# A change to a kernel

A Trainium2 kernel in raw Bass for eight cores. Each change is traced through the code before it is run; then its result is given, and at the end why.

## The inputs

The reference program's inputs, by name, type and shape, before any split over the cores:

~~~text
x: float32 [8, 512, 256]
ctx_1024: float32 [8, 1024, 256]
mask_BxSxS2_if1: int32 [8, 512, 1024]
L0_xattn_w_q: float32 [256, 256]
L0_xattn_b_q: float32 [256]
L0_xattn_w_k: float32 [256, 256]
L0_xattn_b_k: float32 [256]
L0_xattn_w_v: float32 [256, 256]
L0_xattn_b_v: float32 [256]
L0_xattn_w_o: float32 [256, 256]
L0_xattn_b_o: float32 [256]
L0_ffn_w_gate: float32 [704, 256]
L0_ffn_w_up: float32 [704, 256]
L0_ffn_w_down: float32 [256, 704]
~~~

## The kernel

This version passes the check below. Parts that the changes do not touch are left out, as marked.

~~~python
import numpy as np
def build(nc, io):
    from concourse import mybir
    from contextlib import ExitStack
    f32, bf16, i32 = mybir.dt.float32, mybir.dt.bfloat16, mybir.dt.int32
    ALU, ACT, AX = mybir.AluOpType, mybir.ActivationFunctionType, mybir.AxisListType
# ... lines 7 to 13 stand in the diff
    HM = P // DK
    MT = H // HM
# ... lines 16 to 21 stand in the diff
    SETS = G * KT
    RING = 6
    NPROB = 3
    BLK = 16
    I = io["w_gate_up"].shape[1] // DC // 2
    IK = io["w_down"].shape[1] // D
    IP = IK * P
    FINE = ((0, 256), (256, 256), (512, I - 512))
    WIDE = ((0, I // 2), (I // 2, I // 2))
# ... lines 31 to 35 left out
    UNIT = 1.5 * 2.0 ** 22
    QSTEPS = 9
    UNTIE = 1.0 - 2.0 ** -22
    WPIECE = 704
    NWP = DC * 2 * I // WPIECE
# ... lines 41 to 48 stand in the diff
    TAIL = [(("gu", 1, 0), (4, 5)), (("op", 2), (AHEAD[2],)), (("op", 3), (AHEAD[3],)), (("gu", 1, 1), (0, 1)),
            (("th", 0, 0), (7,)), (("th", 0, 1), (6,)), (("th", 0, 2), (7,)), (("dn", 0), (6,)), (("tq", 2), (2,)), (("tq", 3), (3,)),
# ... lines 51 to 60 stand in the diff
    ABS = [st[1:] for st in BY_ACT if st[0] == "abs"]
    FIRST = [st for t in sorted(EARLY) for st in EARLY[t]]
    REDO = [st for t in range(TT) for st in [("op", t), ("tq", t)] + [("gu", t, ch) for ch in range(len(FINE))] + [("th", t, 0), ("th", t, 1), ("dn", t)]]
    F_STEPS = [(0,) + st for st in FIRST] + [(0,) + st for st, _ in TAIL] + [(1,) + st for st in REDO]
    FI = {st: k for k, st in enumerate(F_STEPS)}
# ... lines 66 to 81 left out
    with ExitStack() as ctx:
        def sb(name, shape, dt=f32):
            return ctx.enter_context(nc.sbuf_tensor(name, shape, dt))
        def pb(name, shape, dt=f32):
            return ctx.enter_context(nc.psum_tensor(name, shape, dt))
        def sem(name):
            return ctx.enter_context(nc.semaphore(name))
        ident, ones8, ones = sb("ident", [P, P]), sb("ones8", [HM, P]), sb("ones", [P, 1])
        neghalf, warm = sb("neghalf", [P, 1]), sb("warm", [P, 512], bf16)
# ... lines 91 to 105 stand in the diff
        pk, pq = sb("pk", [HM, MT, 2]), sb("pq", [HM, HALVES, MT])
        bound, diag = sb("bound", [HM, HALVES, MT]), sb("diag", [HM, HALVES, MT, HM])
        bsh = sb("bsh", [P, HALVES, MT, 2])
        v_aug = sb("v_aug", [P, KT, H, DK + 1])
# ... lines 110 to 116 stand in the diff
        g_v = mask_in[:, 0:2, :].rearrange("p t s -> p (t s)").bitcast(f32).rearrange("p (k e) -> p k e", k=KT)
        x2, xq = sb("x2", [P, TT, D]), sb("xq", [P, TT, D])
        y = xn
        hid, qm, xm = sb("hid", [P, TT, IP]), sb("qm", [P, 2, DPIECE]), sb("xm", [P, TH, D])
# ... lines 121 to 126 stand in the diff
        wsc, wrs = (sb(n, [P, (DC * 2 * I + IK * D) // BLK]) for n in ("wsc", "wrs"))
        score = pb("score", [P, RING, 512])
        o_ps, bankM = pb("o_ps", [P, 512]), pb("bankM", [P, 512])
        def f_bank_of(k, n=0):
# ... lines 131 to 138 stand in the diff
        id0, id_ready, head_cut, head_ready, neg_ready, vones_ready, ones_ready, warm_ready, fac_ready, pad_ready = (
            sem(n) for n in ("id0", "id_ready", "head_cut", "head_ready", "neg_ready", "vones_ready",
                             "ones_ready", "warm_ready", "fac_ready", "pad_ready"))
        mv_ready, eps_added, rstd_ready, xn_ready = (sem(n) for n in ("mv_ready", "eps_added", "rstd_ready", "xn_ready"))
        xt_filled, xt_kept = sem("xt_filled"), sem("xt_kept")
        k_filled, k_kept, k_squared = sem("k_filled"), sem("k_kept"), sem("k_squared")
        q_filled, q_squared, q1_squared, qz_ready = (sem(n) for n in ("q_filled", "q_squared", "q1_squared", "qz_ready"))
        k1_filled, k1_kept, k1_squared, xt1_kept = sem("k1_filled"), sem("k1_kept"), sem("k1_squared"), sem("xt1_kept")
        n_filled, n_taken, diag_ready, b_filled, b_ready = (sem(n) for n in ("n_filled", "n_taken", "diag_ready", "b_filled", "b_ready"))
# ... lines 148 to 159 stand in the diff
        y_added, y_stored, y_again, dve_chain, passed = sem("y_added"), sem("y_stored"), sem("y_again"), sem("dve_chain"), sem("passed")
        block = ctx.enter_context(nc.Block())
        def f_freed(eng, k):
            gu = F_STEPS[k][1] == "gu"
            eng.wait_ge(f_taken if gu else f_copied, sum((st[1] == "gu") == gu for st in F_STEPS[:k + 1]))
        def piece(k):
            if k < NWP:
                n, lo, raw, dst = WPIECE, k * WPIECE, wgu_raw, wguT[:].rearrange("p c n -> p (c n)")
# ... lines 168 to 176 left out
        def v_bank(kt):
            whole = o_ps[:] if kt < 2 else score[:, 5, :] if kt < 4 else bankM[:]
            return whole[:, D * (kt % 2):D * (kt % 2 + 1)]
# ... lines 180 to 186 left out
            return eng.value_load(flag_word[0:1, 0:1], min_val=0, max_val=1)
        @block.sync
# ... lines 189 to 198 stand in the diff
                load(wgu_raw[:, cols], io["w_gate_up"][:, cols], wgu_loaded[u])
            load(xres[:, 2:4, :], io["x"][:, 2:4, :], x_loaded[1])
# ... lines 201 to 226 left out
        def _(pool):
# ... lines 228 to 242 left out
            def inv_std(var, out, added, ready, n):
                nc.gpsimd.tensor_scalar(out, var, EPS, None, ALU.add).then_inc(added, 1)
                pool.wait_ge(added, n + 1)
                nc.gpsimd.tensor_tensor(out, out, neghalf[:].to_broadcast([P, out.shape[1]]), ALU.pow).then_inc(ready, 1)
            def scale_weight(k):
                b, nb, raw, _ = piece(k)
                pool.wait_ge(w_rounded, k + 1)
                nc.gpsimd.tensor_tensor(blocks_of(raw), blocks_of(raw), each(wsc[:, b:b + nb]), ALU.mult).then_inc(w_scaled, 1)
# ... lines 251 to 266 stand in the diff
            scale_weight(1)
            pool.wait_ge(xn_ready, TT)
            pool.wait_ge(bo_loaded, 16)
            for t in range(TT):
                nc.gpsimd.tensor_tensor(xres[:, t, :], xres[:, t, :], bo[:], ALU.add).then_inc(xres_ready, 1)
# ... lines 272 to 305 left out
            add_residual(2)
        @block.scalar
# ... lines 308 to 320 stand in the diff
                wide = len(F_BANKS[k]) == 2
                if wide:
                    act.wait_ge(gate_filled, WIDES.index(st) + 1)
# ... lines 324 to 331 stand in the diff
                elif kind == "tq":
                    nc.scalar.copy(xqT[:, t], bank[:, 0:D].rearrange("p (c s) -> p c s", c=DC)).then_inc(f_copied, 1)
                elif kind == "gu":
                    o, n = pieces(st[0], t)[st[3]]
                    if wide:
                        ins = nc.scalar.activation(hid[:, t, o:o + n], bank[:, 0:n], ACT.Silu)
                    else:
                        ins = nc.scalar.activation(hid[:, t, o:o + n], bank[:, 0:n], ACT.Tanh, scale=0.5)
                    ins.then_inc(f_tanh, 1)
# ... lines 341 to 367 stand in the diff
                hf, m = divmod(g, MT)
                act.wait_ge(qk_done, t + 1)
# ... lines 370 to 373 left out
                u = 2 * (s % (RING // 2))
                nc.scalar.activation(prob[:, t % NPROB, 2 * p:2 * p + 2, :], score[:, u:u + 2, :], ACT.Exp, scale=SCALE,
# ... lines 376 to 387 stand in the diff
            with act.If(flag > 0):
                for r in range(H * TT):
                    alone(act, g_shifted, r + 1)
                    nc.scalar.activation(g_prob, g_prob, ACT.Exp, bias=g_max[:, 1:2], scale=SCALE,
                                         accum_out=g_den[:, 0:1]).then_inc(g_exp, 1)
# ... lines 393 to 398 left out
        def _(dve):
            count = [0]
            rounded_to = [0] * (NWP + 2)
            def link(ins):
                count[0] += 1
                ins.then_inc(dve_chain, 1)
                dve.wait_ge(dve_chain, count[0])
            def round_stage(k, v, sc, rs, m, pre):
                if k == 0:
                    return nc.vector.tensor_reduce(sc, blocks_of(v), AX.X, ALU.max, apply_absolute_value=True)
                if k == 1:
                    return nc.vector.tensor_scalar(sc, sc, pre[0], 1e-12, ALU.mult, ALU.max)
                if k == 2:
                    return nc.vector.reciprocal(rs, sc)
                if k == 3:
                    return nc.vector.scalar_tensor_tensor(blocks_of(v), blocks_of(v), pre[1], each(rs), ALU.mult, ALU.mult)
                if k == 4:
                    return nc.vector.tensor_scalar(m.bitcast(i32), v.bitcast(i32), 0x7F800000, None, ALU.bitwise_and)
                if k == 5:
                    return nc.vector.tensor_scalar(m, m, 1.0, MAGIC, ALU.max, ALU.mult)
                if k == 6:
                    return nc.vector.tensor_tensor(v, v, m, ALU.add)
                if k == 7:
                    return nc.vector.tensor_tensor(v, v, m, ALU.subtract)
                return nc.vector.tensor_tensor(blocks_of(v), blocks_of(v), each(sc), ALU.mult)
# ... lines 424 to 458 left out
            def moments(u):
                dve.wait_ge(x_loaded[u], 16)
                for t in (2 * u, 2 * u + 1):
                    ins = nc.vector.bn_stats(stat[:, t, :], xres[:, t, :])
                link(ins)
                for t in (2 * u, 2 * u + 1):
                    ins = nc.vector.bn_aggr(mv[:, t, :], stat[:, t, :])
                ins.then_inc(mv_ready, 1)
            def scaled(u):
                dve.wait_ge(mv_ready, u + 1)
                dve.wait_ge(rstd_ready, u + 1)
                for t in (2 * u, 2 * u + 1):
                    nc.vector.tensor_scalar(xn[:, t, :], xres[:, t, :], mv[:, t, 0:1], rstd[:, t:t + 1],
                                            ALU.subtract, ALU.mult).then_inc(xn_ready, 1)
# ... lines 473 to 485 stand in the diff
                nc.vector.scalar_tensor_tensor(qz[:, m, hf], src, bq[:, m:m + 1], pm[:].unsqueeze(2).to_broadcast([P, PAR, SH]),
                                               ALU.add, ALU.mult).then_inc(qz_ready, 1)
            def square_q1(m):
                dve.wait_ge(qz_ready, 2 + m + 1)
                link(nc.vector.tensor_tensor(qsq[:, 1, m, :], qz[:, m, 1, 0, :], qz[:, m, 1, 1, :], ALU.add))
                nc.vector.tensor_tensor(qsq[:, 1, m, :], qsq[:, 1, m, :], qsq[:, 1, m, :], ALU.mult).then_inc(q1_squared, 1)
            def peak_k(n, m, half, bank):
                dve.wait_ge(n_filled, n)
                nc.vector.tensor_reduce(pk[:, m, half:half + 1], bank[0:HM, :], AX.X, ALU.max).then_inc(n_taken, 1)
            def peak_q(n, hf, bank):
                dve.wait_ge(n_filled, n)
                nc.vector.tensor_reduce(pq[:, hf, :], bank[0:HM, :].rearrange("p (m q) -> p m q", m=MT), AX.X, ALU.max).then_inc(n_taken, 1)
# ... lines 498 to 506 left out
            def shifts(n, hf, ms, bank):
                dve.wait_ge(b_filled, n)
                src = bank[:, 0:HM * len(ms)].rearrange("p (e h) -> p e h", h=4)
                nc.vector.tensor_reduce(bsh[:, hf, ms[0]:ms[-1] + 1, :].rearrange("p m e -> p (m e)"), src, AX.X, ALU.min).then_inc(b_ready, 1)
            def keep_v(kt):
                if kt == 0:
                    dve.wait_ge(bv_loaded, 16)
                    dve.wait_ge(vones_ready, 1)
                dve.wait_ge(v_filled, (2, 2, 4, 4)[kt] if kt < 4 else kt + 1)
                bank = v_bank(kt)
# ... lines 517 to 527 stand in the diff
            def flag_out():
                dve.wait_ge(fl_filled, 1)
                link(nc.vector.tensor_scalar(flag_word[:, 0:1], bankM[0:1, 0:1], 0.5, None, ALU.is_gt))
                nc.vector.tensor_copy(flag_word[:, 1:2], flag_word[:, 0:1]).then_inc(flag_ready, 1)
            def o_step(g):
                hf, m = divmod(g, MT)
# ... lines 534 to 538 left out
                link(nc.vector.tensor_tensor(oc[:].rearrange("p (c a d) -> p a c d", a=PAR, d=DK),
                                             oT[:].rearrange("p (a c r) -> p a c r", a=PAR, r=32)[:, :, :, 0:DK],
                                             oden[:].rearrange("p (a c) -> p a c", a=PAR).unsqueeze(3).to_broadcast([P, PAR, SH // 32, DK]),
                                             ALU.mult))
# ... lines 543 to 569 stand in the diff
                                             apply_absolute_value=True))
                dve.wait_ge(rscale_ready, u + 1)
# ... lines 572 to 592 left out
            def hidden(t, ch, again=0):
# ... lines 594 to 601 left out
                else:
                    link(nc.vector.scalar_tensor_tensor(hg, hg, 1.0, bank[:, 0:n], ALU.add, ALU.mult))
                    nc.vector.scalar_tensor_tensor(hg, hg, 0.5, bank[:, n:2 * n], ALU.mult, ALU.mult).then_inc(f_taken, 1)
            def hidden_again(t):
                b0 = D // BLK
                tiles = []
                for ch, (lo, n) in enumerate(FINE):
                    f_freed(dve, FI[(1, "gu", t, ch)])
                    hi = lo + n
# ... lines 611 to 643 stand in the diff
                done = [0]
# ... lines 645 to 698 left out
            nc.vector.memset(ones8[:], 1.0).then_inc(ones_ready, 1)
# ... lines 700 to 727 stand in the diff
            weight((0, 1), 3, 4)
# ... lines 729 to 768 left out
            o_step(2)
# ... lines 770 to 806 stand in the diff
        @block.tensor
# ... lines 808 to 816 stand in the diff
                    for t in range(TH):
                        pe.wait_ge(xn_ready, TH * hf + t + 1)
                        ins = nc.tensor.transpose(bank[:, SH * c + P * t:SH * c + P * (t + 1)], xn[:, TH * hf + t, c * P:(c + 1) * P], ident[:])
                ins.then_inc(xt_filled, 1)
# ... lines 821 to 831 stand in the diff
            def bounds(n, hf, ms, bank):
                pe.wait_ge(diag_ready, n)
                mm(bank[:, 0:HM * len(ms)], ones8[:], diag[:, hf, ms[0]:ms[-1] + 1, :].rearrange("p m h -> p (m h)")).then_inc(b_filled, 1)
            def qk(t):
# ... lines 836 to 853 stand in the diff
                             qz[rows, m, hf].rearrange("p a q -> p (a q)"))
                ins.then_inc(qk_done, 1)
            def pv(t):
                g, kt = divmod(t, KT)
                hf, m = divmod(g, MT)
# ... lines 859 to 868 left out
            def f_step(st):
# ... lines 870 to 879 left out
                        pe.wait_ge(o_free, G)
# ... lines 881 to 894 stand in the diff
                        ins = nc.tensor.transpose(bank[:, j * P:(j + 1) * P], xq[:, t, j * P:(j + 1) * P], ident[:])
# ... lines 896 to 971 left out
            def side(t, slot):
# ... lines 973 to 989 stand in the diff
                        pe.wait_ge(flagcol_ready, 1)
# ... lines 991 to 997 stand in the diff
                    bounds(2, 0, (1,), bankM)
# ... lines 999 to 1016 left out
                        f_step((0,) + st)
# ... lines 1018 to 1049 stand in the diff
                    qk(t)
                    side(t, 0)
# ... lines 1052 to 1068 left out
def chunked(w):
    k, n = w.shape
    return np.ascontiguousarray(w.reshape(k // 128, 128, n).transpose(1, 0, 2))
def laid_out(i):
# ... lines 1073 to 1076 left out
    shared = {"w_gate_up": blocks(gate_up), "w_down": blocks(filled)}
    for n in "vo":
# ... lines 1079 to 1085 stand in the diff
    for c in range(i["x"].shape[0]):
# ... lines 1087 to 1093 stand in the diff
    import concourse.bacc as bacc
    from concourse import mybir
# ... lines 1096 to 1098 left out
    io = {name: nc.dram_tensor(name, a.shape, mybir.dt.from_np(a.dtype), kind="ExternalInput").ap()
# ... lines 1100 to 1104 left out
~~~

## The check

Each version is built for the chip and then run in the instruction-level simulator with its race detector on. The run must end, and the outputs must be finite and agree with the reference within bounds. A version can fail by a data race, a semaphore race, a deadlock, NaN or inf, wrong values, a read of memory that it has not written, or a refusal by the build. The simulator fills memory that was never written with NaN and refuses most reads of bytes that still belong to an earlier tile.

## Change 1, to the kernel above

~~~diff
--- before.py
+++ after.py
@@ -7,7 +7,7 @@
     P = 128
     TT, D = io["x"].shape[1:]
     S = TT * P
-    S2 = io["ctx"].shape[3] * 2
+    S2 = io["ctx"].shape[3] * io["ctx"].shape[1]
     H, DK = 16, 16
     KT = S2 // P
     DC = D // P
@@ -16,6 +16,7 @@
     PAR = 2
     GH = P // 32
     HALVES = 2
+    QUARTERS = 4
     TH = TT // HALVES
     SH = S // HALVES
     G = HALVES * MT
@@ -41,8 +42,9 @@
     DPIECE = IK * D // 2
     WARM = 16
     BANKM = 7
-    EARLY = {17: [("op", 0)], 18: [("op", 1)], 21: [("tq", 0)], 22: [("tq", 1)], 25: [("gu", 0, 0)], 27: [("gu", 0, 1)], 29: [("gu", 0, 2)]}
+    EARLY = {17: [("op", 0)], 18: [("op", 1)], 22: [("tq", 0)], 23: [("tq", 1)], 25: [("gu", 0, 0)], 27: [("gu", 0, 1)], 29: [("gu", 0, 2)]}
     FLAG_AT = 24
+    LOOKS = {8: 0, 10: 1, 17: 2, 18: 3}
     AHEAD = {2: 2, 3: 3}
     def pieces(again, t):
         return FINE if again or t == 0 else WIDE
@@ -51,10 +53,10 @@
             (("gu", 2, 0), (4, 5)), (("gu", 2, 1), (0, 1)), (("gu", 3, 0), (2, 3)), (("th", 1, 0), (7,)), (("th", 1, 1), (6,)),
             (("dn", 1), (4,)), (("gu", 3, 1), (6, 7)), (("th", 2, 0), (5,)), (("th", 2, 1), (0,)), (("dn", 2), (1,)),
             (("th", 3, 0), (2,)), (("th", 3, 1), (3,)), (("dn", 3), (4,))]
-    BY_ACT = [("abs", 0, 2), ("gu", 1, 0), ("op", 2), ("op", 3), ("gu", 1, 1), ("th", 0, 0), ("th", 0, 1), ("th", 0, 2),
-              ("absx", 2), ("absx", 3), ("dn", 0), ("tq", 2), ("tq", 3), ("abs", 1, 0), ("abs", 1, 1), ("gu", 2, 0), ("gu", 2, 1), ("abs", 2, 0),
-              ("gu", 3, 0), ("th", 1, 0), ("th", 1, 1), ("abs", 2, 1), ("dn", 1), ("gu", 3, 1), ("abs", 3, 0), ("th", 2, 0), ("th", 2, 1),
-              ("abs", 3, 1), ("dn", 2), ("th", 3, 0), ("th", 3, 1), ("dn", 3)]
+    BY_ACT = [("gu", 1, 0), ("less", 2), ("op", 2), ("less", 3), ("op", 3), ("gu", 1, 1), ("th", 0, 0), ("th", 0, 1), ("th", 0, 2),
+              ("absx", 2), ("absx", 3), ("dn", 0), ("tq", 2), ("tq", 3), ("abs", 1, 0, 2), ("gu", 2, 0), ("gu", 2, 1),
+              ("gu", 3, 0), ("th", 1, 0), ("th", 1, 1), ("abs", 2, 0, 2), ("abs", 3, 0, 1), ("dn", 1), ("gu", 3, 1), ("th", 2, 0), ("th", 2, 1),
+              ("abs", 3, 1, 2), ("dn", 2), ("th", 3, 0), ("th", 3, 1), ("dn", 3)]
     BY_POOL = [(0, 0), (0, 1), (0, 2), (1, 0), (1, 1), (2, 0), (2, 1), (3, 0)]
     BY_DVE = [(3, 1)]
     ADDED = [0, 1, 2]
@@ -91,15 +93,14 @@
         primed = sb("primed", [P, 1])
         headsum, pm = sb("headsum", [P, HM], bf16), sb("pm", [P, PAR])
         bv, bo = sb("bv", [P, D]), sb("bo", [P, D])
-        wk_in, wq_in = sb("wk_in", [P, DC * D + MT]), sb("wq_in", [P, DC * D + MT])
-        wkT, wqT = (w[:, 0:DC * D].rearrange("p (c n) -> p c n", c=DC) for w in (wk_in, wq_in))
-        bk, bq = wk_in[:, DC * D:DC * D + MT], wq_in[:, DC * D:DC * D + MT]
+        wk_in, wq_in = sb("wk_in", [P, MT, DC * P + 1]), sb("wq_in", [P, MT, DC * P + 1])
+        bk, bq = wk_in[:, :, DC * P], wq_in[:, :, DC * P]
         wvT, woT = sb("wvT", [P, DC, D]), sb("woT", [P, DC, D])
         wgu_raw, wguT = sb("wgu_raw", [P, DC * 2 * I]), sb("wguT", [P, DC, 2 * I])
         wd_raw, wdT = sb("wd_raw", [P, IK * D]), sb("wdT", [P, IK, D])
         xres, xn = sb("xres", [P, TT, D]), sb("xn", [P, TT, D])
         stat, mv, rstd = sb("stat", [P, TT, 6]), sb("mv", [P, TT, 2]), sb("rstd", [P, TT])
-        xT, cT = sb("xT", [P, HALVES, DC, SH]), sb("cT", [P, 2, DC, 512])
+        xT, cT = sb("xT", [P, HALVES, DC, SH]), sb("cT", [P, QUARTERS, DC, S2 // QUARTERS])
         kT = sb("kT", [P, MT, S2])
         qz = sb("qz", [P, MT, HALVES, PAR, SH])
         ksq, qsq = sb("ksq", [P, MT, S2], bf16), sb("qsq", [P, HALVES, MT, SH], bf16)
@@ -110,7 +111,7 @@
         prob = sb("prob", [P, NPROB, GH, 512])
         oT, oden, oc = sb("oT", [P, 512]), sb("oden", [P, 16]), sb("oc", [P, SH])
         on = sb("on", [P, MT, S])
-        mask_in, lows = sb("mask_in", [P, TT, S2], i32), sb("lows", [P, S2], i32)
+        mask_in, zeros = sb("mask_in", [P, TT, S2], i32), sb("zeros", [P, TT])
         flags, flagcol, flag_word = sb("flags", [P, 4]), sb("flagcol", [P, 1]), sb("flag_word", [1, 2], i32)
         g_mask, g_keep, g_prob, g_probT = (prob[:, k // 2, 2 * (k % 2):2 * (k % 2) + 2, :].rearrange("p a s -> p (a s)") for k in range(4))
         g_max, g_den = sb("g_max", [P, 2]), sb("g_den", [P, 2])
@@ -121,6 +122,7 @@
         fm, fx = sb("fm", [P, 2, IP], bf16), sb("fx", [P, TH, D], bf16)
         hqT, xqT = sb("hqT", [P, TT, IK, P]), sb("xqT", [P, TT, DC, P])
         stat2, mv2 = sb("stat2", [P, TT, 6]), sb("mv2", [P, TT, 2])
+        negmean = sb("negmean", [P, TT])
         rstd2, rscale, rfac = sb("rstd2", [P, TT]), sb("rscale", [P, TT, 2]), sb("rfac", [P, 2])
         g_var, g_std, g_tmp = sb("g_var", [P, 1]), sb("g_std", [P, 1]), sb("g_tmp", [P, 1])
         qsc, qrs = sb("qsc", [P, TT, (D + I) // BLK]), sb("qrs", [P, TT, (D + I) // BLK])
@@ -131,8 +133,9 @@
             u = F_BANKS[k][n]
             return score[:, u, :] if u < RING else (o_ps, bankM)[u - RING][:]
         x_loaded = [sem(f"x_loaded{u}") for u in range(HALVES)]
-        ctx_loaded = [sem(f"ctx_loaded{u}") for u in range(2)]
-        wk_loaded, wq_loaded, wv_loaded, wo_loaded, wd_loaded = (sem(f"w_{n}_loaded") for n in ("k", "q", "v", "o", "d"))
+        ctx_loaded = [sem(f"ctx_loaded{u}") for u in range(3)]
+        wk_loaded = [sem(f"w_k_loaded{m}") for m in range(MT)]
+        wq_loaded, wv_loaded, wo_loaded, wd_loaded = (sem(f"w_{n}_loaded") for n in ("q", "v", "o", "d"))
         bv_loaded, bo_loaded = (sem(f"b_{n}_loaded") for n in ("v", "o"))
         wgu_loaded = [sem(f"w_gu_loaded{u}") for u in range(2)]
         mask_loaded = [sem(f"mask_loaded{u}") for u in range(2)]
@@ -148,12 +151,12 @@
         v_filled, v_taken = sem("v_filled"), sem("v_taken")
         qk_done, exp_done, pv_done, o_free, o_norm = (sem(n) for n in ("qk_done", "exp_done", "pv_done", "o_free", "o_norm"))
         wgu_ready, wd_ready, w_rounded, w_scaled = (sem(n) for n in ("wgu_ready", "wd_ready", "w_rounded", "w_scaled"))
-        mask_seen, lows_ready, flagcol_ready, fl_filled, flag_ready = (sem(n) for n in ("mask_seen", "lows_ready", "flagcol_ready", "fl_filled", "flag_ready"))
+        mask_seen, flagcol_ready, fl_filled, flag_ready = (sem(n) for n in ("mask_seen", "flagcol_ready", "fl_filled", "flag_ready"))
         g_loaded, g_score, g_free, g_shifted, g_exp, g_scaled, g_turned, g_copied, g_out, g_kept, dve_g, g_root, g_rooted = (
             sem("g_" + n) for n in ("loaded", "score", "free", "shifted", "exp", "scaled", "turned", "copied", "out", "kept", "dve",
                                     "root", "rooted"))
-        f_filled, gate_filled, f_copied, f_taken, f_tanh, xres_ready, mv2_ready, xc_taken = (
-            sem(n) for n in ("f_filled", "gate_filled", "f_copied", "f_taken", "f_tanh", "xres_ready", "mv2_ready", "xc_taken"))
+        f_filled, gate_filled, f_copied, f_taken, f_tanh, xres_ready, mv2_ready, neg_made, xc_ready = (
+            sem(n) for n in ("f_filled", "gate_filled", "f_copied", "f_taken", "f_tanh", "xres_ready", "mv2_ready", "neg_made", "xc_ready"))
         eps2_added, rstd2_ready, rscale_ready, xq_ready, hq_ready = (
             sem(n) for n in ("eps2_added", "rstd2_ready", "rscale_ready", "xq_ready", "hq_ready"))
         h_scaled, h_abs, h_rounded, hq_made, x_scaled, x_abs = (sem(n) for n in ("h_scaled", "h_abs", "h_rounded", "hq_made", "x_scaled", "x_abs"))
@@ -189,10 +192,8 @@
         def _(sp):
             def load(dst, src, s):
                 sp.dma_start(dst, src).then_inc(s, 16)
-            load(cT[:, 0], io["ctx"][:, 0], ctx_loaded[0])
-            load(wvT[:], io["w_v"], wv_loaded)
-            sp.wait_ge(ctx_loaded[0], 16)
-            load(cT[:, 1], io["ctx"][:, 1], ctx_loaded[1])
+            for u, (lo, hi) in enumerate(((0, 1), (1, 2), (2, QUARTERS))):
+                load(cT[:, lo:hi], io["ctx"][:, lo:hi], ctx_loaded[u])
             load(bv[:], io["b_v"].partition_broadcast(P), bv_loaded)
             for u in range(2):
                 cols = slice(DC * I * u, DC * I * (u + 1))
@@ -251,16 +252,6 @@
             pool.wait_ge(neg_ready, 1)
             pool.wait_ge(mv_ready, 1)
             inv_std(mv[:, 0:2, 1], rstd[:, 0:2], eps_added, rstd_ready, 0)
-            for u in range(2):
-                pool.wait_ge(mask_loaded[u], 16)
-                nc.gpsimd.tensor_tensor(mask_in[:, 2 * u, :], mask_in[:, 2 * u, :], mask_in[:, 2 * u + 1, :], ALU.mult).then_inc(mask_seen, 1)
-            pool.wait_ge(mask_seen, 2)
-            nc.gpsimd.tensor_tensor(lows[:], mask_in[:, 0, :], mask_in[:, 2, :], ALU.mult).then_inc(mask_seen, 1)
-            n = S2
-            while n > 256:
-                n //= 2
-                pool.wait_ge(mask_seen, 3 + (S2 // (2 * n)).bit_length() - 1)
-                nc.gpsimd.tensor_tensor(lows[:, 0:n], lows[:, 0:n], lows[:, n:2 * n], ALU.mult).then_inc(mask_seen if n > 256 else lows_ready, 1)
             pool.wait_ge(mv_ready, 2)
             inv_std(mv[:, 2:4, 1], rstd[:, 2:4], eps_added, rstd_ready, 1)
             scale_weight(0)
@@ -308,13 +299,23 @@
         def _(act):
             def load(dst, src, s):
                 act.dma_start(dst, src).then_inc(s, 16)
-            load(wk_in[:], io["w_k"], wk_loaded)
+            for m in range(MT):
+                load(wk_in[:, m], io["w_k"][:, m], wk_loaded[m])
+            load(wvT[:], io["w_v"], wv_loaded)
             load(xres[:, 0:2, :], io["x"][:, 0:2, :], x_loaded[0])
             load(wq_in[:], io["w_q"], wq_loaded)
             act.wait_ge(ones_ready, 1)
             nc.scalar.activation(primed[:], ones[:], ACT.Exp)
-            def square_k(lo, src):
-                nc.scalar.activation(ksq[:, 0, lo:lo + src.shape[1]], src, ACT.Square, bias=bk[:, 0:1]).then_inc(k_squared, 1)
+            def square_k(m, lo, n, ready):
+                nc.scalar.activation(ksq[:, m, lo:lo + n], kT[:, m, lo:lo + n], ACT.Square).then_inc(ready, 1)
+            def look(t):
+                act.wait_ge(mask_loaded[t // 2], 16)
+                nc.scalar.activation(mask_in[:, t, :].bitcast(f32), mask_in[:, t, :], ACT.Relu, scale=-1.0, bias=1.0,
+                                     accum_out=zeros[:, t:t + 1]).then_inc(mask_seen, 1)
+            def less_mean(t):
+                act.wait_ge(neg_made, t - TH + 1)
+                bank = f_bank_of(FI[(0, "op", t)])
+                nc.scalar.activation(xq[:, t, :], bank[:, 0:D], ACT.Identity, bias=negmean[:, t:t + 1]).then_inc(xc_ready, 1)
             def evac(st):
                 k, kind, t = FI[st], st[1], st[2]
                 bank = f_bank_of(k)
@@ -324,8 +325,8 @@
                 else:
                     act.wait_ge(f_filled, k + 1)
                 if kind == "op":
-                    if st[0] == 0 and t >= TH:
-                        act.wait_ge(xc_taken, t - TH + 1)
+                    if st[0] == 0:
+                        act.wait_ge(neg_made, t - TH + 1)
                     nc.scalar.copy(x2[:, t, :], bank[:, 0:D]).then_inc(f_copied, 1)
                 elif kind == "dn":
                     nc.scalar.copy(y[:, t, :], bank[:, 0:D]).then_inc(f_copied, 1)
@@ -341,27 +342,28 @@
                 else:
                     js = blocks_in(st)
                     nc.scalar.copy(hqT[:, t, js[0]:js[-1] + 1, :].rearrange("p k t -> p (k t)"), bank[:, 0:P * len(js)]).then_inc(f_copied, 1)
-            def magnitude(t, ch):
-                act.wait_ge(h_scaled, ABS.index((t, ch)) + 1)
-                lo, n = pieces(0, t)[ch]
-                nc.scalar.activation(fm[:, t % 2, lo:lo + n], hid[:, t, lo:lo + n], ACT.Abs, scale=2.0 ** 22).then_inc(h_abs, 1)
+            def magnitude(t, first, end):
+                act.wait_ge(h_scaled, ABS.index((t, first, end)) + 1)
+                lo, hi = WIDE[first][0], sum(WIDE[end - 1])
+                nc.scalar.activation(fm[:, t % 2, lo:hi], hid[:, t, lo:hi], ACT.Abs, scale=2.0 ** 22).then_inc(h_abs, 1)
             def magnitude_x(t):
                 act.wait_ge(x_scaled, t - TH + 1)
                 nc.scalar.activation(fx[:, t - TH, :], xq[:, t, :], ACT.Abs, scale=2.0 ** 22).then_inc(x_abs, 1)
-            act.wait_ge(k_kept, 1)
-            square_k(0, score[:, 0, :])
-            act.wait_ge(k1_kept, 1)
-            nc.scalar.activation(ksq[:, 1, 0:512], score[:, 1, :], ACT.Square, bias=bk[:, 1:2]).then_inc(k1_squared, 1)
+            for u in range(2):
+                act.wait_ge(k_kept, u + 1)
+                square_k(0, 256 * u, 256, k_squared)
+                act.wait_ge(k1_kept, u + 1)
+                square_k(1, 256 * u, 256, k1_squared)
             act.wait_ge(xt_filled, 1)
-            nc.scalar.copy(xT[:, 0].rearrange("p c s -> p (c s)"), score[:, 2, :]).then_inc(xt_kept, 1)
+            nc.scalar.copy(xT[:, 0].rearrange("p c s -> p (c s)"), bankM[:]).then_inc(xt_kept, 1)
+            act.wait_ge(k_filled, 4)
+            nc.scalar.activation(ksq[:, 0, 768:S2], score[:, 2, 0:256], ACT.Square, bias=bk[:, 0:1]).then_inc(k_squared, 1)
+            act.wait_ge(k_kept, 3)
+            square_k(0, 512, 256, k_squared)
             act.wait_ge(q_filled, 1)
-            nc.scalar.activation(qsq[:, 0, 1, :], score[:, 5, 0:SH], ACT.Square, bias=bq[:, 1:2]).then_inc(q_squared, 1)
+            nc.scalar.activation(qsq[:, 0, 1, :], score[:, 1, 0:SH], ACT.Square, bias=bq[:, 1:2]).then_inc(q_squared, 1)
             act.wait_ge(qz_ready, 1)
             nc.scalar.activation(qsq[:, 0, 0, :], score[:, 4, 0:SH], ACT.Square, bias=bq[:, 0:1]).then_inc(q_squared, 1)
-            act.wait_ge(k_filled, 3)
-            square_k(768, score[:, 2, 0:256])
-            act.wait_ge(k_kept, 2)
-            square_k(512, score[:, 3, 0:256])
             for s in range(2 * SETS):
                 t, p = divmod(s, 2)
                 g, kt = divmod(t, KT)
@@ -376,12 +378,17 @@
                                      bias=bsh[:, hf, m, p:p + 1]).then_inc(exp_done, 1)
                 if p == 1:
                     for st in EARLY.get(t, []):
-                        evac((0,) + st)
+                        if st[0] != "op":
+                            evac((0,) + st)
+                    if t in LOOKS:
+                        look(LOOKS[t])
             for st in BY_ACT:
                 if st[0] == "abs":
                     magnitude(*st[1:])
                 elif st[0] == "absx":
                     magnitude_x(st[1])
+                elif st[0] == "less":
+                    less_mean(st[1])
                 else:
                     evac((0,) + st)
             flag = flag_of(act)
@@ -473,13 +480,13 @@
             def keep_k(n, lo, src):
                 dve.wait_ge(k_filled, n)
                 nc.vector.tensor_scalar(kT[:, 0, lo:lo + src.shape[1]], src, bk[:, 0:1], None, ALU.add).then_inc(k_kept, 1)
-            def keep_k1(half, bank):
-                dve.wait_ge(k1_filled, half + 1)
-                nc.vector.tensor_scalar(kT[:, 1, 512 * half:512 * (half + 1)], bank, bk[:, 1:2], None, ALU.add).then_inc(k1_kept, 1)
-            def square_k1(half):
-                dve.wait_ge(k1_kept, half + 1)
-                src = kT[:, 1, 512 * half:512 * (half + 1)]
-                nc.vector.tensor_tensor(ksq[:, 1, 512 * half:512 * (half + 1)], src, src, ALU.mult).then_inc(k1_squared, 1)
+            def keep_k1(n, lo, src):
+                dve.wait_ge(k1_filled, n)
+                nc.vector.tensor_scalar(kT[:, 1, lo:lo + src.shape[1]], src, bk[:, 1:2], None, ALU.add).then_inc(k1_kept, 1)
+            def square_k1():
+                dve.wait_ge(k1_kept, 3)
+                src = kT[:, 1, 512:S2]
+                nc.vector.tensor_tensor(ksq[:, 1, 512:S2], src, src, ALU.mult).then_inc(k1_squared, 1)
             def masked(hf, m, bank):
                 dve.wait_ge(q_filled, hf + 1)
                 src = bank.unsqueeze(1).to_broadcast([P, PAR, SH])
@@ -517,11 +524,11 @@
                 nc.vector.tensor_tensor(v_aug[:, kt, :, 0:DK], bank.rearrange("p (h e) -> p h e", e=DK),
                                         bv[:].rearrange("p (h e) -> p h e", e=DK), ALU.add).then_inc(v_taken, 1)
             def flag_inputs():
-                dve.wait_ge(lows_ready, 1)
-                link(nc.vector.tensor_reduce(flags[:, 0:1], lows[:, 0:256], AX.X, ALU.min))
+                dve.wait_ge(mask_seen, TT)
+                link(nc.vector.tensor_reduce(flags[:, 0:1], zeros[:], AX.X, ALU.max))
                 dve.wait_ge(b_ready, 3)
                 link(nc.vector.tensor_reduce(flags[:, 1:2], bsh[:].rearrange("p f m e -> p (f m e)"), AX.X, ALU.min))
-                link(nc.vector.tensor_scalar(flags[:, 2:3], flags[:, 0:1], 0.5, None, ALU.is_ge))
+                link(nc.vector.tensor_scalar(flags[:, 2:3], flags[:, 0:1], 0.0, None, ALU.is_le))
                 link(nc.vector.tensor_scalar(flags[:, 3:4], flags[:, 1:2], -ROOM, None, ALU.is_ge))
                 link(nc.vector.tensor_tensor(flagcol[:], flags[:, 2:3], flags[:, 3:4], ALU.mult))
                 nc.vector.tensor_scalar(flagcol[:], flagcol[:], -1.0, 1.0, ALU.mult, ALU.add).then_inc(flagcol_ready, 1)
@@ -543,27 +550,31 @@
                 nc.vector.transpose(on[:, m, SH * hf:SH * (hf + 1)], oc[:]).then_inc(o_norm, 1)
             def project(t, again=0):
                 k = FI[(again, "op", t)]
-                late = t >= TH and not again
-                if late:
+                if again:
+                    f_freed(dve, k)
+                else:
                     dve.wait_ge(f_filled, k + 1)
-                else:
+                    nc.vector.tensor_tensor(x2[:, t, :], f_bank_of(k)[:, 0:D], xres[:, t, :], ALU.add).then_inc(f_copied, 1)
                     f_freed(dve, k)
-                src = f_bank_of(k)[:, 0:D] if late else x2[:, t, :]
-                link(nc.vector.bn_stats(stat2[:, t, :], src))
+                link(nc.vector.bn_stats(stat2[:, t, :], x2[:, t, :]))
                 nc.vector.bn_aggr(mv2[:, t, :], stat2[:, t, :]).then_inc(mv2_ready, 1)
                 dve.wait_ge(mv2_ready, t + 1 + again * TT)
-                ins = nc.vector.tensor_scalar(xq[:, t, :], src, mv2[:, t, 0:1], None, ALU.subtract)
-                if late:
-                    ins.then_inc(xc_taken, 1)
-                    dve.wait_ge(xc_taken, t - TH + 1)
-                else:
-                    link(ins)
+                link(nc.vector.tensor_scalar(xq[:, t, :], x2[:, t, :], mv2[:, t, 0:1], None, ALU.subtract))
+            def project_late(t):
+                k = FI[(0, "op", t)]
+                dve.wait_ge(f_filled, k + 1)
+                link(nc.vector.bn_stats(stat2[:, t, :], f_bank_of(k)[:, 0:D]))
+                nc.vector.bn_aggr(mv2[:, t, :], stat2[:, t, :]).then_inc(mv2_ready, 1)
+                dve.wait_ge(mv2_ready, t + 1)
+                nc.vector.tensor_scalar(negmean[:, t:t + 1], mv2[:, t, 0:1], -1.0, None, ALU.mult).then_inc(neg_made, 1)
             def inputs_again(t):
                 nb = D // BLK
                 rounded([(xq[:, t, :], qsc[:, t, 0:nb], qrs[:, t, 0:nb], xm[:, t % 2, :], (rscale[:, t, 0:1], rscale[:, t, 1:2]))], xq_ready)
             def inputs(u, by_act):
                 nb = D // BLK
                 ts = range(TH * u, TH * u + TH)
+                if by_act:
+                    dve.wait_ge(xc_ready, TH)
                 v, m = (w.rearrange("p t d -> p (t d)") for w in (xq[:, TH * u:TH * u + TH, :], xm[:]))
                 sc, rs = qsc[:, TH * u:TH * u + TH, 0:nb], qrs[:, TH * u:TH * u + TH, 0:nb]
                 link(nc.vector.tensor_reduce(sc, xq[:, TH * u:TH * u + TH, :].rearrange("p t (b e) -> p t b e", e=BLK), AX.X, ALU.max,
@@ -611,33 +622,36 @@
                     bs = slice(b0 + lo // BLK, b0 + hi // BLK)
                     tiles.append((hid[:, t, lo:hi], qsc[:, t, bs], qrs[:, t, bs], qm[:, t % 2, lo:hi], (1.0 / 6.0, UNTIE)))
                 rounded(tiles, hq_ready)
-            def of_chunk(t, ch):
-                lo, n = pieces(0, t)[ch]
-                bs = slice((D + lo) // BLK, (D + lo + n) // BLK)
-                return hid[:, t, lo:lo + n], qsc[:, t, bs], qrs[:, t, bs], fm[:, t % 2, lo:lo + n]
-            def front(t, ch):
-                v, sc, rs, m = of_chunk(t, ch)
-                f_freed(dve, FI[(0, "gu", t, ch)])
+            def of_chunks(t, first, end):
+                lo = pieces(0, t)[first][0]
+                hi = sum(pieces(0, t)[end - 1])
+                bs = slice((D + lo) // BLK, (D + hi) // BLK)
+                return hid[:, t, lo:hi], qsc[:, t, bs], qrs[:, t, bs], fm[:, t % 2, lo:hi]
+            def front(t, first, end):
+                v, sc, rs, m = of_chunks(t, first, end)
+                f_freed(dve, FI[(0, "gu", t, end - 1)])
                 for k in range(3):
                     link(round_stage(k, v, sc, rs, m, (1.0 / 6.0, UNTIE)))
                 ins = round_stage(3, v, sc, rs, m, (1.0 / 6.0, UNTIE))
-                if (t, ch) in ABS:
+                if (t, first, end) in ABS:
                     ins.then_inc(h_scaled, 1)
                 else:
                     link(ins)
-            def back(t, ch):
-                v, sc, rs, m = of_chunk(t, ch)
-                if (t, ch) in ABS:
-                    dve.wait_ge(h_abs, ABS.index((t, ch)) + 1)
+            def back(t, first, end):
+                v, sc, rs, m = of_chunks(t, first, end)
+                if (t, first, end) in ABS:
+                    dve.wait_ge(h_abs, ABS.index((t, first, end)) + 1)
                     link(nc.vector.scalar_tensor_tensor(v, m, UNIT, v, ALU.max, ALU.subtract))
-                    ins = nc.vector.scalar_tensor_tensor(v, m, UNIT, v, ALU.max, ALU.subtract)
+                    for ch in range(first, end):
+                        v, sc, rs, m = of_chunks(t, ch, ch + 1)
+                        ins = nc.vector.scalar_tensor_tensor(v, m, UNIT, v, ALU.max, ALU.subtract)
+                        if (t, ch) in BY_POOL:
+                            ins.then_inc(h_rounded, 1)
                 else:
                     for k in range(4, 7):
                         link(round_stage(k, v, sc, rs, xm[:, 0, 0:v.shape[1]], None))
-                    ins = round_stage(7, v, sc, rs, xm[:, 0, 0:v.shape[1]], None)
-                if (t, ch) in BY_POOL:
-                    ins.then_inc(h_rounded, 1)
-                else:
+                    ins = round_stage(7, v, sc, rs, xm[:, 0, 0:v.shape[1]], None).then_inc(h_rounded, 1)
+                if (t, end - 1) in BY_DVE:
                     link(ins)
                     round_stage(8, v, sc, rs, m, None).then_inc(hq_ready, 1)
             def general():
@@ -700,28 +714,30 @@
             dve.sem_inc(g_kept, 1)
             dve.wait_ge(head_ready, 1)
             link(nc.vector.tensor_reduce(pm[:], headsum[:].rearrange("p (a b) -> p b a", b=PAR), AX.X, ALU.add))
-            moments(0)
-            keep_k(1, 0, score[:, 0, :])
-            scaled(0)
-            keep_k1(0, score[:, 1, :])
-            peak_k(1, 0, 0, bankM)
+            keep_k(1, 0, score[:, 0, 0:256])
+            keep_k1(1, 0, score[:, 1, 0:256])
             keep_v(0)
             keep_v(1)
+            keep_k(2, 256, score[:, 2, 0:256])
+            keep_k1(2, 256, score[:, 3, 0:256])
+            moments(0)
+            keep_v(2)
+            keep_v(3)
+            scaled(0)
+            peak_k(1, 0, 0, score[:, 4, :])
+            keep_k(3, 512, score[:, 0, 0:256])
+            dve.wait_ge(k_squared, 3)
+            keep_k(4, 768, score[:, 2, 0:256])
             masked(0, 0, score[:, 4, 0:SH])
             dve.wait_ge(q_squared, 1)
-            masked(0, 1, score[:, 5, 0:SH])
-            keep_k(2, 512, score[:, 3, 0:256])
-            dve.wait_ge(k_squared, 2)
-            keep_k(3, 768, score[:, 2, 0:256])
-            peak_q(2, 0, o_ps)
-            keep_v(2)
-            keep_v(3)
-            peak_k(3, 0, 1, score[:, 4, :])
+            masked(0, 1, score[:, 1, 0:SH])
+            peak_k(2, 0, 1, score[:, 5, :])
+            peak_q(3, 0, o_ps)
             spread(0, (0,), 3)
             shifts(1, 0, (0,), o_ps)
             weight((0,), 0, 1)
-            keep_k1(1, bankM[:])
-            square_k1(1)
+            keep_k1(3, 512, bankM[:])
+            square_k1()
             weight((1,), 0, 1)
             weight((0, 1), 1, 3)
             keep_v(4)
@@ -770,37 +786,33 @@
             flag_out()
             weight((4, 5), 6, 8)
             hidden(0, 0)
-            front(0, 0)
-            back(0, 0)
+            front(0, 0, 1)
+            back(0, 0, 1)
             weight((4, 5), 8, 9)
             hidden(0, 1)
-            front(0, 1)
-            back(0, 1)
+            front(0, 1, 2)
+            back(0, 1, 2)
             hidden(0, 2)
-            front(0, 2)
+            front(0, 2, 3)
+            back(0, 2, 3)
             o_step(3)
-            back(0, 2)
+            project_late(2)
+            project_late(3)
             hidden(1, 0)
-            project(2)
-            project(3)
+            inputs(1, True)
             hidden(1, 1)
-            inputs(1, True)
-            front(1, 0)
-            front(1, 1)
-            back(1, 0)
-            back(1, 1)
+            front(1, 0, 2)
             hidden(2, 0)
-            front(2, 0)
+            back(1, 0, 2)
             hidden(2, 1)
-            front(2, 1)
-            back(2, 0)
+            front(2, 0, 2)
             hidden(3, 0)
-            front(3, 0)
-            back(2, 1)
+            front(3, 0, 1)
+            back(2, 0, 2)
             hidden(3, 1)
-            back(3, 0)
-            front(3, 1)
-            back(3, 1)
+            back(3, 0, 1)
+            front(3, 1, 2)
+            back(3, 1, 2)
             flag = flag_of(dve)
             with dve.If(flag > 0):
                 general()
@@ -808,9 +820,9 @@
         def _(pe):
             def mm(out, lhsT, rhs, start=True, stop=True):
                 return nc.tensor.matmul(out, lhsT, rhs, start=start, stop=stop)
-            def project_k(bank, m, half, lo=0):
+            def project_k(bank, m, quarter):
                 for c in range(DC):
-                    ins = mm(bank, wkT[:, c, m * P:(m + 1) * P], cT[:, half, c, lo:lo + bank.shape[1]], c == 0, c == DC - 1)
+                    ins = mm(bank, wk_in[:, m, c * P:(c + 1) * P], cT[:, quarter, c, :], c == 0, c == DC - 1)
                 return ins
             def turn_x(bank, hf):
                 for c in range(DC):
@@ -821,11 +833,11 @@
             def project_q(banks, hf):
                 for m in range(MT):
                     for c in range(DC):
-                        ins = mm(banks[m], wqT[:, c, m * P:(m + 1) * P], xT[:, hf, c, :], c == 0, c == DC - 1)
+                        ins = mm(banks[m], wq_in[:, m, c * P:(c + 1) * P], xT[:, hf, c, :], c == 0, c == DC - 1)
                 ins.then_inc(q_filled, 1)
             def project_v(kt):
                 for c in range(DC):
-                    ins = mm(v_bank(kt), cT[:, kt // 4, c, kt % 4 * P:(kt % 4 + 1) * P], wvT[:, c, :], c == 0, c == DC - 1)
+                    ins = mm(v_bank(kt), cT[:, kt // 2, c, kt % 2 * P:(kt % 2 + 1) * P], wvT[:, c, :], c == 0, c == DC - 1)
                 ins.then_inc(v_filled, 1)
             def norms(bank, squares):
                 mm(bank[0:HM, :], headsum[:], squares).then_inc(n_filled, 1)
@@ -836,18 +848,20 @@
                 g, kt = divmod(t, KT)
                 hf, m = divmod(g, MT)
                 if t == 0:
-                    pe.wait_ge(k_kept, 3)
+                    pe.wait_ge(k_kept, 4)
                     pe.wait_ge(k_squared, 3)
-                    pe.wait_ge(k1_squared, 1)
+                    pe.wait_ge(k1_kept, 2)
+                    pe.wait_ge(qz_ready, 2)
+                    pe.wait_ge(q_squared, 1)
                 else:
                     pe.wait_ge(exp_done, 2 * t - 1)
                 if t == 1:
-                    pe.wait_ge(n_taken, 3)
-                    pe.wait_ge(v_taken, 4)
+                    pe.wait_ge(q_squared, 2)
+                    pe.wait_ge(n_taken, 2)
                 if kt == 0:
                     pe.wait_ge(qz_ready, g + 1)
                     if g == 1:
-                        pe.wait_ge(k1_kept, 2)
+                        pe.wait_ge(k1_kept, 3)
                 for j in range(GH):
                     rows = slice(32 * j, 32 * j + 32)
                     ins = mm(score[:, (GH * t + j) % RING, :], kT[rows, m, kt * P:(kt + 1) * P],
@@ -881,14 +895,13 @@
                 if k == FI[(0, "gu", 0, 0)]:
                     pe.wait_ge(flag_ready, 1)
                 if kind == "op":
-                    ahead = not again and t in AHEAD
-                    if not ahead:
-                        pe.wait_ge(xres_ready, t + 1)
+                    ahead, summed = not again and t in AHEAD, not again and t < TH
+                    if again:
                         mm(bank[:, 0:D], ident[:], xres[:, t, :], True, False)
-                        pe.wait_ge(wo_loaded, 16)
+                    pe.wait_ge(wo_loaded, 16)
                     pe.wait_ge(o_norm, G + 1 if again else MT * (t // TH + 1))
                     for j in range(DC - 1 if ahead else 0, DC):
-                        ins = mm(bank[:, 0:D], on[:, j, t * P:(t + 1) * P], woT[:, j, :], False, j == DC - 1)
+                        ins = mm(bank[:, 0:D], on[:, j, t * P:(t + 1) * P], woT[:, j, :], summed and j == 0, j == DC - 1)
                 elif kind == "tq":
                     pe.wait_ge(xq_ready, t + 1 + again * TT)
                     for j in range(DC):
@@ -973,17 +986,17 @@
                 if slot == 0:
                     if t == 0:
                         bounds(1, 0, (0,), o_ps)
-                        pe.wait_ge(n_taken, 1)
-                        project_k(bankM[:], 1, 1).then_inc(k1_filled, 1)
+                        project_k(bankM[:, 0:256], 1, 2)
+                        project_k(bankM[:, 256:512], 1, 3).then_inc(k1_filled, 1)
                     elif t == 1:
-                        pe.wait_ge(k1_kept, 2)
+                        pe.wait_ge(k1_kept, 3)
                         project_v(4)
                     elif t in (2, 3, 4):
                         pe.wait_ge(v_taken, t + 3)
                         project_v(t + 3)
                     elif t == 5:
                         pe.wait_ge(v_taken, KT)
-                        pe.wait_ge(k1_squared, 1)
+                        pe.wait_ge(k1_squared, 2)
                         norms(bankM, ksq[:, 1, 0:512])
                     elif t == FLAG_AT:
                         f_freed(pe, FI[(0, "tq", 1)])
@@ -991,7 +1004,7 @@
                         mm(bankM[0:1, 0:1], flagcol[:], ones[:]).then_inc(fl_filled, 1)
                 elif t == 5:
                     pe.wait_ge(n_taken, 4)
-                    pe.wait_ge(k1_squared, 2)
+                    pe.wait_ge(k1_squared, 3)
                     norms(bankM, ksq[:, 1, 512:S2])
                 elif t == 6:
                     pe.wait_ge(n_taken, 5)
@@ -1018,32 +1031,38 @@
             pe.wait_ge(warm_ready, 1)
             for _ in range(WARM):
                 mm(bankM[:], warm[:, 0:P], warm[:])
-            pe.wait_ge(wk_loaded, 16)
             pe.wait_ge(ctx_loaded[0], 16)
-            project_k(score[:, 0, :], 0, 0).then_inc(k_filled, 1)
-            project_k(score[:, 1, :], 1, 0).then_inc(k1_filled, 1)
-            pe.wait_ge(head_ready, 1)
-            pe.wait_ge(k_squared, 1)
-            norms(bankM, ksq[:, 0, 0:512])
-            pe.wait_ge(id_ready, 1)
-            turn_x(score[:, 2, :], 0)
+            pe.wait_ge(wk_loaded[0], 16)
+            project_k(score[:, 0, 0:256], 0, 0).then_inc(k_filled, 1)
+            pe.wait_ge(wk_loaded[1], 16)
+            project_k(score[:, 1, 0:256], 1, 0).then_inc(k1_filled, 1)
             pe.wait_ge(wv_loaded, 16)
             project_v(0)
             project_v(1)
+            pe.wait_ge(ctx_loaded[1], 16)
+            project_k(score[:, 2, 0:256], 0, 1).then_inc(k_filled, 1)
+            project_k(score[:, 3, 0:256], 1, 1).then_inc(k1_filled, 1)
+            project_v(2)
+            project_v(3)
+            pe.wait_ge(head_ready, 1)
+            pe.wait_ge(k_squared, 2)
+            norms(score[:, 4, :], ksq[:, 0, 0:512])
+            pe.wait_ge(id_ready, 1)
+            turn_x(bankM, 0)
+            pe.wait_ge(ctx_loaded[2], 16)
+            pe.wait_ge(k_kept, 2)
+            project_k(score[:, 0, 0:256], 0, 2).then_inc(k_filled, 1)
+            project_k(score[:, 2, 0:256], 0, 3).then_inc(k_filled, 1)
             pe.wait_ge(wq_loaded, 16)
             pe.wait_ge(xt_kept, 1)
-            project_q((score[:, 4, 0:SH], score[:, 5, 0:SH]), 0)
-            pe.wait_ge(ctx_loaded[1], 16)
-            project_k(score[:, 3, 0:256], 0, 1, 0).then_inc(k_filled, 1)
-            project_k(score[:, 2, 0:256], 0, 1, 256).then_inc(k_filled, 1)
-            pe.wait_ge(v_taken, 2)
+            pe.wait_ge(n_taken, 1)
+            pe.wait_ge(k1_kept, 1)
+            project_q((score[:, 4, 0:SH], score[:, 1, 0:SH]), 0)
+            pe.wait_ge(v_taken, 4)
+            pe.wait_ge(k_squared, 4)
+            norms(score[:, 5, :], ksq[:, 0, 512:S2])
             pe.wait_ge(q_squared, MT)
             norms(o_ps, qsq[:, 0].rearrange("p m q -> p (m q)"))
-            pe.wait_ge(qz_ready, 2)
-            project_v(2)
-            project_v(3)
-            pe.wait_ge(k_squared, 3)
-            norms(score[:, 4, :], ksq[:, 0, 512:S2])
             pe.wait_ge(ones_ready, 2)
             for t in range(SETS + 1):
                 if t < SETS:
@@ -1079,7 +1098,9 @@
         shared[f"w_{n}"] = chunked(np.asarray(i[f"L0_xattn_w_{n}"]).T)
     for n in "qk":
         w, b = np.asarray(i[f"L0_xattn_w_{n}"]), np.asarray(i[f"L0_xattn_b_{n}"])
-        shared[f"w_{n}"] = np.ascontiguousarray(np.concatenate([chunked(w.T).reshape(128, -1), b.reshape(-1, 128).T], axis=1))
+        turned = chunked(w.T).reshape(128, w.shape[1] // 128, -1, 128).transpose(0, 2, 1, 3)
+        turned = turned.reshape(128, turned.shape[1], -1)
+        shared[f"w_{n}"] = np.ascontiguousarray(np.concatenate([turned, b.reshape(-1, 128).T[:, :, None]], axis=2))
     for n in "vo":
         shared[f"b_{n}"] = np.ascontiguousarray(i[f"L0_xattn_b_{n}"])
     per_core = []
@@ -1087,7 +1108,7 @@
         ctx = chunked(np.asarray(i["ctx_1024"][c]).T)
         per_core.append(dict(
             shared, x=chunked(np.asarray(i["x"][c])),
-            ctx=np.ascontiguousarray(ctx.reshape(128, ctx.shape[1], 2, -1).transpose(0, 2, 1, 3)),
+            ctx=np.ascontiguousarray(ctx.reshape(128, ctx.shape[1], 4, -1).transpose(0, 2, 1, 3)),
             mask=chunked(np.asarray(i["mask_BxSxS2_if1"][c]))))
     return per_core
 def kernel(**inputs):
~~~

### Trace

1. The diff, in order.
- `S2` is `shape[3] * shape[1]`; `QUARTERS` is new. `EARLY` moves `tq` to 22 and 23. `LOOKS` is new. `BY_ACT` gains `less` and spans of chunks.
- `wk_in`/`wq_in` become [P, MT, 257]; `cT` has four quarters; `lows` becomes `zeros`; `negmean` is new.
- Semaphores: three `ctx_loaded`, one `wk_loaded` per m; `neg_made`, `xc_ready` added; `lows_ready`, `xc_taken` gone.
- Loads are reordered, and Pool loses the mask product.
- ACT squares K from `kT`, and gets `look` and `less_mean`.
- DVE: `keep_k1`, `square_k1`, `flag_inputs`, `project`, `project_late`, `front`/`back` spans and both call sequences.
- PE: quarter projections, prologue banks, `qk` waits, side work, the `op` step.
- Host layouts of `w_q`, `w_k` and `ctx`.

2. Shapes and layouts. The host makes ctx (128, 4, DC, 256), so S2 = 1024 and `cT` matches it. For `w_k`, `turned` is (128, MT, DC*128), and the bias adds a last column. `bk = wk_in[:, :, DC * P]` is then [P, MT] with step 257, and `bk[:, 0:1]` is a legal [P, 1] operand. `project_v(7)` reads quarter 3, columns 128 to 255. These agree.

3. Could a prologue bank be reused too soon? Bank 0 gets K quarter 0, then quarter 2 after `k_kept` 2. Bank 2 gets quarter 1, then quarter 3 after the same wait. ACT now squares from `kT`, so only DVE read the earlier contents. Bank 4 takes norms, then Q after `n_taken` 1; bank 1 takes Q after `k1_kept` 1. Bank 5 holds V tiles 2 and 3, and its norms wait for `v_taken` 4, which covers `o_ps` too. `bankM` takes turned x; `xt_kept` 1 stands before `project_q`, hence before side 0 writes it again.

4. Could ACT and DVE read one bank together? The Trainium skill's PSUM page counts read against read as a collision. Bank 2: ACT squares it after `k_filled` 4, and DVE reads it only after `k_squared` 3. Bank 1: ACT's `q_squared` 1 precedes `masked(0, 1, ...)`. Bank 4: `qz_ready` 1 precedes ACT's read. All three are ordered.

5. First `qk` trips. t = 0 writes banks 0 to 3: `k_kept` 4 frees 0 and 2 of DVE, `k_squared` 3 frees 2 of ACT, `qz_ready` 2 and `q_squared` 1 free 1, `k1_kept` 2 frees 3. t = 1 writes 4, 5, 0, 1: `q_squared` 2, `n_taken` 2 and `exp_done` 1 cover them; `v_taken` 4 was met earlier. At g = 1, `k1_kept` 3 covers all of `kT[:, 1]`. The last trip uses only the ring rule through `exp_done` 61.

6. Can `k1_squared` be met by the wrong increments? ACT gives two and DVE one. DVE waits for `k_squared` 3 before `square_k1`, and ACT issues that square after both k1 squares; the PSUM page calls ScalarE's queue strict FIFO. The waits for 2 and 3 therefore mean what they say.

7. Does the prologue close a cycle? PE needs `k_squared` 2, which needs `k_kept` 1, 2 and `k1_kept` 1, all before DVE's `moments(0)`. `turn_x` needs `scaled(0)`, ahead of `peak_k(1, ...)`. `norms(score[:, 5, :])` needs `k_squared` 4, from ACT after `k_kept` 3, ahead of DVE's wait for `q_filled`. No cycle.

8. `look`: `relu(1 - mask)` goes in place over 4-byte elements and sums into `zeros`; ACT waits for `mask_loaded[t // 2]`. DVE waits for `mask_seen` 4, and a maximum of at most 0 means an all-ones mask. The call site of `flag_inputs` is left out, so whether DVE waits there before freeing `o_ps` cannot be settled.

9. Tail. `ABS` is (1,0,2), (2,0,2), (3,0,1), (3,1,2), the order of the `front` calls that increment `h_scaled`. `h_rounded` follows `BY_POOL`: t = 0 gives three, `back(1, 0, 2)` and `back(2, 0, 2)` two each, `back(3, 0, 1)` one. `back(3, 1, 2)` rescales on DVE. `magnitude(3, 0, 1)` writes `fm[:, 1]` after `back(1, 0, 2)` has read it, by DVE order. `front(2, 0, 2)` follows both `hidden(2, ...)` calls.

10. `less_mean(2)` reads the bank after `neg_made` 1, which follows DVE's linked `bn_stats`. `inputs(1, True)` waits for `xc_ready` 2. `f_copied` takes two DVE increments for steps 0 and 1; ACT's `tq` cannot start before `xq_ready`, which follows them. That mix is ordered.

11. The new read of `xres`. For t = 0 and 1 PE used to run `pe.wait_ge(xres_ready, t + 1)` and an identity matmul. The new branch starts with `summed and j == 0` and waits only for `wo_loaded` and `o_norm`. DVE now does `dve.wait_ge(f_filled, k + 1)` and then `tensor_tensor(x2[:, t, :], f_bank_of(k)[:, 0:D], xres[:, t, :], ALU.add)`. Who orders that read after Pool's in-place `xres[:, t, :] + bo`, which increments `xres_ready`?

12. `xn_ready` runs from DVE to Pool, so it orders only DVE's earlier reads. `rstd_ready` 2 is given before Pool's add. `f_filled` carries `o_norm` and PE's history, without `xres_ready` for these rows. The identity matmuls of rows 2 and 3 use banks 2 and 3, which the score ring still holds at t = 17. Pool's second-norm work depends on `project` itself. No printed wait joins Pool's write to this read. A DVE wait on a later Pool product in the omitted lines 729 to 768 would close it, but none is shown.

13. The two accesses are far apart in usual timing, so the values may be right, yet distance orders nothing. The prologue, tail and layouts close. The unsettled place of `flag_inputs` ranks second. The forecast is a data race on `xres[:, 0, :]` between Pool's bias add and DVE's sum in `project(0)`, with a pass possible if an omitted line orders them.

Verdict before the run: it fails with a data race (chance of passing: 38 in 100).

### Result

The version failed with a data race.

~~~text
RaceCondition: Single-core race (core 0)
READ(xres) without proper synchronization with prior op WRITE(xres) which is Pool instruction #22, but this READ is only synchronized with Pool instructions through #21.
Prior Instruction I-145 :  PL TensorTensor wait:S[b_o_loaded]>=16 out=[dt.float32@xres_set:[[1024, 128], [1, 256]]] in=[dt.float32@xres_set:[[1024, 128], [1, 256]], dt.float32@bo_set:[[256, 128], [1, 256]]] op=AluOpType.add  update:S[xres_ready]++1
Current Instruction I-988 : DVE TensorTensor wait:S[f_filled]>=1 out=[dt.float32@x2_set:[[1024, 128], [1, 256]]] in=[dt.float32@bankM_set:[[512, 128], [1, 256]], dt.float32@xres_set:[[1024, 128], [1, 256]]] op=AluOpType.add  update:S[f_copied]++1
~~~

## Trying a fix

Steps 11 and 12 found this fault. The message's write, Pool instruction #22 (I-145), is the bias add that increments `xres_ready`; its read, I-988, is DVE's sum into `x2` in `project(0)`, which waits only for `f_filled`. DVE needs its own wait for `xres_ready`, t + 1.

~~~diff
--- before.py
+++ after.py
@@ -555,4 +555,5 @@
                 else:
                     dve.wait_ge(f_filled, k + 1)
+                    dve.wait_ge(xres_ready, t + 1)
                     nc.vector.tensor_tensor(x2[:, t, :], f_bank_of(k)[:, 0:D], xres[:, t, :], ALU.add).then_inc(f_copied, 1)
                     f_freed(dve, k)
~~~

Pool makes its four bias adds in row order, each adding one to `xres_ready`, so t + 1 covers the row that DVE reads, for both early rows. Pool's adds depend on `xn_ready` and the load of `bo`, both given without `project`, so no cycle is likely. The count could be disturbed only by an increment in omitted lines. The remaining risk is a second fault hidden behind this one, such as the read of the same rows in the general branch or the place of `flag_inputs`. Chance of passing: 77 in 100.

The patched version passed the check.

The pass confirms that the wait orders Pool's add before DVE's sum in the simulator; the patched version was not run on a chip. The wait cures the fault and keeps the residual add on DVE. It gives up only the freedom of DVE's queue to run ahead of Pool's add of that row. `project_late` does not read `xres`, so it needs no such wait. No run shows that the general branch, which the forecast names, was taken.

## Why change 1 failed

The rule is that a semaphore orders a read only when the reader waits for it, or for something that carries it. It comes from the message and the code; the Trainium skill's overview page agrees that engines synchronize only through semaphores. Before the change, `pe.wait_ge(xres_ready, t + 1)` ahead of PE's identity matmul protected these rows.

On a chip (not run) nothing orders the pair, so a late bias add, for example behind `bo_loaded`, would give rows without the bias. With the usual timing the values are likely right.

The trace in hindsight. Steps 11 and 12 decided it: PE's removed wait, then a search through `xn_ready`, `rstd_ready` and `f_filled` for another edge. Two counts hold when taken again. The `h_rounded` increments of step 9 sum to eight, which is the length of `BY_POOL`. The `exp_done` 1 of step 5 is `2 * t - 1` at t = 1.

Step 8 left the place of `flag_inputs` open, and step 12 left open a later Pool wait in omitted lines. The message settles the second: no such edge exists for this read. The patched version has the same `flag_inputs` and passes, so the first doubt closes for the simulator.

To carry over. When an operand moves from one engine's instruction to another's, list the waits that guarded that operand for the old reader and find each on the new reader's queue, or in a semaphore that still carries it.
